# A change to a kernel

A Trainium2 kernel in raw Bass. Each change is traced through the code before it is run; then its result is given, and at the end why.

## The inputs

From the reference program:

~~~python
kernel_name = 'mk_adaln_ffn_d1_seqx_r2_54912a'
_drawn_inputs = setup_inputs
def setup_inputs(seed: int=0):
    np.random.seed(seed)
    _w = jnp.asarray
    def _rec_inputs():
        import jax
        import jax.numpy as jnp
        _rk = jax.random.key(seed)
        x = -7.109e-05 + 0.9999 * jax.random.normal(jax.random.fold_in(_rk, 1), (8, 512, 512), jnp.float32)
        _lenS = 512 - jax.random.randint(jax.random.fold_in(_rk, 7), (8,), 0, max(1, 512 // 4) + 1, jnp.int32)
        _lenS2 = 512 - jax.random.randint(jax.random.fold_in(_rk, 8), (8,), 0, max(1, 512 // 4) + 1, jnp.int32)
        cond_512 = 0.0061147 + 1.02565 * jax.random.normal(jax.random.fold_in(_rk, 11), (8, 256), jnp.float32)
        return (x, cond_512)
    x, cond_512 = _rec_inputs()
    def _L0_cond_setup():
        import jax, jax.numpy as jnp
        import numpy as np
        W_DIM = 256
        CLAMP = 256.0
        key = jax.random.key(seed)
        ks = jax.random.split(key, 6)
        B, L, C = (8, 4096, 512)
        return {'x': jax.random.normal(ks[0], (B, L, C), dtype=jnp.float32), 'w': jax.random.normal(ks[1], (B, W_DIM), dtype=jnp.float32), 'weight': jax.random.normal(ks[2], (C, C), dtype=jnp.float32), 'bias': jax.random.normal(ks[3], (C,), dtype=jnp.float32), 'affine_w': jax.random.normal(ks[4], (C, W_DIM), dtype=jnp.float32), 'affine_b': jnp.ones((C,), dtype=jnp.float32)}
    _L0_cond_all = _L0_cond_setup()
    _L0_cond_in = {k: v for k, v in _L0_cond_all.items() if k in ('weight', 'bias', 'affine_w', 'affine_b')}
    del _L0_cond_all
    def _L0_ffn_setup():
        import jax, jax.numpy as jnp
        import numpy as np
        from math import ceil
        CAPACITY_FACTOR = 2.0
        MIN_CAPACITY = 4
        key = jax.random.key(seed)
        ks = jax.random.split(key, 4)
        B, S, D, Di, E = (4, 1024, 512, 2048, 8)
        x = jax.random.normal(ks[0], (B, S, D), dtype=jnp.float32)
        Wr = jax.random.normal(ks[1], (D, E), dtype=jnp.float32) * D ** (-0.5)
        W1 = jax.random.normal(ks[2], (E, D, Di), dtype=jnp.float32) * D ** (-0.5)
        b1 = jnp.zeros((E, Di), dtype=jnp.float32)
        W2 = jax.random.normal(ks[3], (E, Di, D), dtype=jnp.float32) * Di ** (-0.5)
        b2 = jnp.zeros((E, D), dtype=jnp.float32)
        return {'x': x, 'Wr': Wr, 'W1': W1, 'b1': b1, 'W2': W2, 'b2': b2}
    _L0_ffn_all = _L0_ffn_setup()
    _L0_ffn_in = {k: v for k, v in _L0_ffn_all.items() if k in ('Wr', 'W1', 'b1', 'W2', 'b2')}
    del _L0_ffn_all
    return {'x': x, 'cond_512': cond_512, 'L0_cond_weight': _L0_cond_in['weight'], 'L0_cond_bias': _L0_cond_in['bias'], 'L0_cond_affine_w': _L0_cond_in['affine_w'], 'L0_cond_affine_b': _L0_cond_in['affine_b'], 'L0_ffn_Wr': _L0_ffn_in['Wr'], 'L0_ffn_W1': _L0_ffn_in['W1'], 'L0_ffn_b1': _L0_ffn_in['b1'], 'L0_ffn_W2': _L0_ffn_in['W2'], 'L0_ffn_b2': _L0_ffn_in['b2']}
def setup_inputs(seed=0):
    import zlib
    import numpy as np
    out = dict(_drawn_inputs(seed))
    spreads = {'L0_cond_affine_b': (1.0, 0.2), 'L0_ffn_b1': (0.0, 0.272), 'L0_ffn_b2': (0.0, 0.1)}
    factors = {}
    for name, (base, spread) in spreads.items():
        noise = np.random.default_rng([zlib.crc32(name.encode()), seed]).standard_normal(out[name].shape)
        drawn = base * np.exp(spread * noise) if base else spread * noise
        out[name] = jnp.asarray(drawn.astype(out[name].dtype))
    for name, factor in factors.items():
        out[name] = (out[name] * factor).astype(out[name].dtype)
    return out
~~~

## The kernel

This version passes the check below. Parts that the changes do not touch are left out, as marked.

~~~python
import concourse.bass as bass
from concourse import mybir
from contextlib import ExitStack
def adaln_moe_kernel(nc, xT, x, condT, WT, biasT, affWT, affbT, WrT, W1, b1T, W2, b2, out):
    f32 = mybir.dt.float32
    f32r = mybir.dt.float32r
    bf16 = mybir.dt.bfloat16
    i32 = mybir.dt.int32
    u32 = mybir.dt.uint32
    u16 = mybir.dt.uint16
    ALU = mybir.AluOpType
    ACT = mybir.ActivationFunctionType
    AX = mybir.AxisListType
    NB = 8
    NT = 32
    E = 8
    K = 1024
    NU = 2 * E
    NJ = 16
    NBLK = NU * NJ
    CLAMP = 256.0
    y_d = nc.dram_tensor("y_rows", (NT * 128, 1024), u16, kind="Internal").ap()
    ctx = ExitStack()
    with ctx:
        def sb(name, shape, dt):
            return ctx.enter_context(nc.sbuf_tensor(name, shape, dt))
        def sem(name):
            return ctx.enter_context(nc.semaphore(name))
        R = sb("Rraw", [128, NJ, 1024], f32)
        W1S = sb("W1S", [128, 3, 2, 512], f32r)
        W2S = sb("W2S", [128, 3, 2, 512], f32r)
        XT = sb("XT", [128, 2, 2, 4, 512], f32r)
        HS = sb("HS", [128, 3, 2, 512], f32r)
        HF = sb("HF", [128, 2, 512], f32)
        XR = sb("XR", [128, 4, 1024], u16)
        XU = sb("XU", [128, 4, 8, 128], u16)
        XF = sb("XF", [128, 2, 512], f32)
        YH = sb("YH", [128, 4, 512], f32r)
        YL = sb("YL", [128, 4, 512], f32r)
        OB = sb("OB", [128, 4, 512], f32)
        B2 = sb("B2", [128, 2, 512], f32)
        OH = sb("OH", [128, 2, 8, 128], bf16)
        RH = sb("RH", [128, 5, NT, 8], bf16)
        V = sb("V", [128, 5, NT, 8], bf16)
        HM = sb("HM", [128, NT, 8], bf16)
        S = sb("S", [128, NT, E], f32)
        S2 = sb("S2", [128, 256], f32)
        slo = sb("slo", [128, NT, E], i32)
        shi = sb("shi", [128, NT, E], i32)
        ident = sb("ident", [128, 128], f32)
        io128 = sb("io128", [128, 128], f32)
        BO = sb("BO", [128, 128], bf16)
        TRI = sb("TRI", [128, 128], bf16)
        b1 = sb("b1", [128, E * NJ], f32)
        idx = sb("idx", [128, E, 8], u32)
        G = sb("G", [128, E, 8], f32)
        cand = sb("cand", [128, 1], i32)
        clo = sb("clo", [128, 1], i32)
        chi = sb("chi", [128, 1], i32)
        cnt = sb("cnt", [128, 1], bf16)
        r1 = sb("r1", [128, 4], bf16)
        affb = sb("affb", [128, 4], f32)
        biasc = sb("biasc", [128, 4], f32)
        wr = sb("wr", [128, 4, E], f32)
        IR = sb("IR", [128, 128], f32r)
        RW = sb("RW", [128, 4, 2 * E], f32r)
        L1 = sb("L1", [2 * E, 512], f32)
        PS = sb("PS", [2 * E, E], f32)
        BOS = sb("BOS", [128, 128], bf16)
        KR = sb("KR", [1, 128], bf16)
        KC = sb("KC", [1, 2], bf16)
        cT = sb("cT", [128, 2, NB], f32)
# ... lines 73 to 80 left out
        def slot2(s):
            return R[:, s:s + 2, :].rearrange("p s n -> p (s n)").rearrange("p (c n) -> p c n", c=4)
        XB = [slot2(14), slot2(12)]
        YT = [slot2(10), slot2(8)]
        WTraw = slot2(6)
        WSQ = slot2(4)
        AWT = R[:, 2, :].rearrange("p (k n) -> p k n", k=2)
        SC = OB[:, :, :].rearrange("p c n -> p (c n)")
        sg, se, mg, me, junk = (SC[:, 256 * i:256 * i + 256] for i in range(5))
        S2h = SC[:, 1280:1408].bitcast(bf16)
        sa = YH[:, 0, 0:256]
        sbq = YH[:, 1, 0:256]
        sr = R[:, 5, 0:256]
        sr2 = R[:, 5, 256:512]
        XW = XF[:, :, :].rearrange("p a n -> p (a n)")
        taken = [0]
        def early(dims, dt):
            n = 1
            for d in dims:
                n *= d
            words = (n + 1) // 2 if dt == bf16 else n
            v = XW[:, taken[0]:taken[0] + words]
            taken[0] += words
            v = v if dt == f32 else v.bitcast(dt)
            v = v[:, 0:n]
            if len(dims) == 2:
                v = v.rearrange("p (a b) -> p a b", a=dims[0])
            return v
# ... lines 109 to 117 left out
        TT = early([11, 8], i32)
        C0 = early([8], i32)
        CN = early([8, 8], i32)
# ... lines 121 to 124 left out
        sw0 = early([2, NT], f32)
        sl0 = early([NT], i32)
        ON = early([128], bf16)
        OS = early([128], bf16)
        DT = early([128], bf16)
        ones = sb("ones", [1, 128], bf16)
        kmag = sb("kmag", [1, 2, 128], bf16)
        Jt = sb("Jt", [128, 128], i32)
        BBt = ctx.enter_context(nc.psum_tensor("BBt", [128, 4, 512], f32))
        Pt = ctx.enter_context(nc.psum_tensor("Pt", [128, 4, 512], f32))
        BB = [BBt[:, i, :] for i in range(4)]
        TB, IB = Pt[:, 0, :], Pt[:, 1, :]
        AB = [Pt[:, 2, :], Pt[:, 3, :]]
        YP = [R[:, 4:6, :].rearrange("p s n -> p (s n)").bitcast(u16).rearrange("p (t k n) -> p t k n", t=4, k=8),
              XU[:, :, :, :]]
        def planes(b, h, c):
            return YP[b % 2][:, :, 4 * h + c, :]
        def words(b, c):
            return YT[b % 2][:, c, :].bitcast(u16).rearrange("p (t n h) -> p t n h", t=4, h=2)
        def wt(hl, c):
            return W1S[:, c, hl, :] if c < 3 else W2S[:, 0, hl, :]
        def halves(n):
            return XF[:, n % 2, :].bitcast(u16).rearrange("p (n h) -> p n h", h=2)
        def onehot(e, q):
            if e == 0 and q >= 2:
                return HF[:, q - 2, :].bitcast(bf16).rearrange("p (k n) -> p k n", k=8)
            return OH[:, q % 2, :, :]
        def x_block(u, t):
            return 10 + t if u == 1 else 6 + 2 * t
        def asf(ap):
            return ap.bitcast(f32)
        s_c = {n: sem(f"s_c_{n}") for n in ("aff", "small", "bias", "b1")}
        s_wt = [sem(f"s_wt{c}") for c in range(4)]
        s_x0 = [sem(f"s_x0{c}") for c in range(4)]
        s_x = [sem(f"s_x{i}") for i in range(2)]
        s_id = sem("s_id")
        s_cst = sem("s_cst")
        s_sp = sem("s_sp")
        s_sty = sem("s_sty")
        s_wsq = sem("s_wsq")
        s_dp = sem("s_dp")
# ... lines 166 to 188 left out
        s_xt = [sem(f"s_xt{i}") for i in range(4)]
# ... lines 190 to 196 left out
        s_cnt = sem("s_cnt")
# ... lines 198 to 207 left out
        s_v = sem("s_v")
# ... lines 209 to 233 left out
        def _(eng):
# ... lines 235 to 244 left out
            def load_w(e, j):
                eng.dma_start(R[:, j, 0:512], W1[e, j]).then_inc(s_raw[j], 16)
                eng.dma_start(R[:, j, 512:1024], W2[e, j]).then_inc(s_raw[j], 16)
            def load_b2(e):
                eng.dma_start(B2[:, e % 2, :], b2[e:e + 1, :].broadcast_to([128, 512])).then_inc(s_b2[e % 2], 16)
            load_w(0, 0)
            load_w(0, 1)
            load_b2(0)
            load_b2(1)
            def y_rows(b):
                eng.wait_ge(s_pu, 4 * (b + 1))
                eng.wait_ge(s_pl, 4 * (b + 1))
                for t in range(4):
                    if b:
                        eng.wait_ge(s_yd[t], 16 * b)
                    eng.dma_start_transpose(XR[:, t, :].rearrange("p (k n) -> p k n", k=8),
                                            YP[b % 2][:, t, :, :].rearrange("p k n -> p (k n)")).then_inc(s_rt[t], 16)
            def y_store(b):
                for t in range(4):
                    n = 4 * b + t
                    eng.wait_ge(s_rt[t], 16 * (b + 1))
                    eng.dma_start(y_d[128 * n:128 * n + 128, :], XR[:, t, :]).then_inc(s_yd[t], 16)
# ... lines 267 to 283 left out
            def transposes(u):
                for t in range(4):
                    n = 4 * (u - 1) + t
                    eng.wait_ge(s_gat[t], 16 * (u + 1))
                    if u:
                        eng.wait_ge(s_it, n + 1)
                        eng.wait_ge(s_il, n + 1)
                    eng.dma_start_transpose(XU[:, t, :, :], XR[:, t, :]).then_inc(s_xt[t], 16)
            transposes(0)
            for j in range(3, 6):
# ... lines 294 to 310 left out
        def _(eng):
            eng.memset(ident[:, :], 0.0).then_inc(s_p, 1)
            eng.wait_ge(s_p, 1)
            eng.affine_select(out=ident[:, :], in_=ident[:, :], compare_op=ALU.not_equal, fill=1.0,
                              base=0, pattern=[[-1, 128]], channel_multiplier=1).then_inc(s_id, 1)
            eng.memset(gtab[:, :], 0.0).then_inc(s_cst, 1)
            eng.iota(io128[:, :], pattern=[[1, 128]], base=0, channel_multiplier=0,
                     allow_small_or_imprecise_dtypes=True).then_inc(s_cst, 1)
            eng.iota(Jt[:, :], pattern=[[1, 128]], base=128, channel_multiplier=-1).then_inc(s_cst, 1)
            eng.iota(V[:, 0, :, :], pattern=[[0, 256]], base=0, channel_multiplier=1,
                     allow_small_or_imprecise_dtypes=True).then_inc(s_cst, 1)
            eng.iota(V[:, 1, :, :], pattern=[[128, NT], [0, 8]], base=0, channel_multiplier=0,
                     allow_small_or_imprecise_dtypes=True).then_inc(s_cst, 1)
            eng.memset(PS[:, :], 0.0).then_inc(s_p, 1)
            eng.wait_ge(s_p, 2)
# ... lines 326 to 328 left out
            eng.affine_select(out=PS[:, :], in_=PS[:, :], compare_op=ALU.not_equal, fill=1.0,
                              base=-E, pattern=[[-1, E]], channel_multiplier=1).then_inc(s_cst, 1)
            eng.memset(KR[:, :], 2.0 ** 64).then_inc(s_cst, 1)
            eng.memset(KC[:, 0:1], -float(K)).then_inc(s_cst, 1)
            eng.memset(ones[:, :], 1.0).then_inc(s_cst, 1)
            eng.memset(ON[:, :], 1.0).then_inc(s_cst, 1)
# ... lines 335 to 337 left out
            eng.memset(kmag[:, 1, :], -1.0).then_inc(s_cst, 1)
            eng.memset(KC[:, 1:2], 0.5).then_inc(s_cst, 1)
            Sf = S[:, :, :].rearrange("p t e -> p (t e)")
            Vf = [V[:, i, :, :].rearrange("p t e -> p (t e)") for i in range(5)]
# ... lines 342 to 355 left out
            eng.tensor_tensor(RH[:, :, :, :], V[:, :, :, 0:1].broadcast_to([128, 5, NT, 8]),
                              HM[:, None, :, :].broadcast_to([128, 5, NT, 8]), ALU.mult).then_inc(s_R, 1)
            def gather(u):
                eng.wait_ge(s_idx, u // 2 + 1)
                for t in range(4):
                    c = 4 * (u % 2) + t
                    if u:
                        eng.wait_ge(s_xt[t], 16 * u)
                    eng.indirect_dma_start(
                        XR[:, t, :], None, y_d[:, :],
                        bass.IndirectOffsetOnAxis(idx[:, u // 2, c:c + 1], 0),
                        bounds_check=NT * 128 - 1, oob_is_err=True).then_inc(s_gat[t], 16)
            def scatter(u):
                if u == 0:
# ... lines 370 to 372 left out
                for t in range(4):
                    c = 4 * (u % 2) + t
                    eng.wait_ge(s_ob, 4 * u + t + 1)
                    eng.indirect_dma_start(
                        out[:, :], bass.IndirectOffsetOnAxis(idx[:, u // 2, c:c + 1], 0),
                        OB[:, t, :], None,
                        bounds_check=NT * 128 - 1, oob_is_err=True,
                        compute_op=ALU.add).then_inc(s_sc, 16)
            for i in range(4):
                eng.wait_ge(s_yd[i], 16 * 8)
# ... lines 383 to 391 left out
        def _(eng):
            def xm_hi(b, cs):
                eng.wait_ge(s_x[b % 2], 16 * ((b + 1) // 2))
                if b >= 2:
                    eng.wait_ge(s_cp, 4 * (b - 1))
                for c in cs:
                    eng.activation(XT[:, b % 2, 0, c, :], XB[b % 2][:, c, :], ACT.Copy,
                                   scale=sty[:, c, b:b + 1]).then_inc(s_xmh, 1)
            def evac(b, o):
                eng.wait_ge(s_cp, 4 * b + o + 1)
                if b >= 2:
                    eng.wait_ge(s_yl, 4 * (b - 1))
                eng.activation(YT[b % 2][:, o, :], BB[o][:, :], ACT.Identity,
                               scale=dco[:, o, b:b + 1], bias=biasc[:, o:o + 1]).then_inc(s_ce, 1)
            def y_hi(b, c):
                if b and c == 0:
                    eng.wait_ge(s_rp, b)
                eng.wait_ge(s_cl, 4 * b + c + 1)
                eng.activation(YH[:, c, :], YT[b % 2][:, c, :], ACT.Copy).then_inc(s_yh, 1)
            def upper(b, c):
                if b >= 2 and c == 0:
                    for t in range(4):
                        eng.wait_ge(s_rt[t], 16 * (b - 1))
                eng.wait_ge(s_cl, 4 * b + c + 1)
                eng.activation(planes(b, 0, c), words(b, c)[:, :, :, 1], ACT.Copy).then_inc(s_pu, 1)
            def l1(b):
                eng.wait_ge(s_rp, b + 1)
                if b:
                    eng.wait_ge(s_lt, b)
                eng.activation(L1[:, :], (TB, IB)[b % 2][0:2 * E, :], ACT.Copy).then_inc(s_l1, 1)
            def exps(b):
                eng.wait_ge(s_lg, b + 1)
                eng.activation(ex[:, :, :], lg[:, :, :], ACT.Exp).then_inc(s_ex, 1)
# ... lines 425 to 434 left out
            eng.activation(RW[:, :, 0:E], wr[:, :, :], ACT.Copy).then_inc(s_wr, 1)
            eng.wait_ge(s_id, 1)
            eng.activation(IR[:, :], ident[:, :], ACT.Copy).then_inc(s_idr, 1)
            eng.wait_ge(s_dvv, 1)
            eng.activation(dsq[:, :, :], dv[:, :, :], ACT.Sqrt).then_inc(s_dsq, 1)
# ... lines 440 to 468 left out
            def w1_hi(i):
                j = i % NJ
                eng.wait_ge(s_raw[j], 32 * (i // 32 + 1))
                if i >= 3:
                    eng.wait_ge(s_A, i - 2)
                elif i < 3:
                    eng.wait_ge(s_cp, 4 * NB)
                eng.activation(W1S[:, i % 3, 0, :], R[:, j, 0:512], ACT.Copy).then_inc(s_w1h, 1)
            def w2_hi(i):
                j = i % NJ
                eng.wait_ge(s_raw[j], 32 * (i // 32 + 1))
                if i >= 3:
                    eng.wait_ge(s_B, i - 2)
                eng.activation(W2S[:, i % 3, 0, :], R[:, j, 512:1024], ACT.Copy).then_inc(s_w2h, 1)
            def x_upper(u, t):
                n = 4 * u + t
                eng.wait_ge(s_xt[t], 16 * (u + 1))
                if n >= 2:
                    eng.wait_ge(s_xl, n - 1)
                eng.activation(halves(n)[:, :, 1], XU[:, t, 0:4, :].rearrange("p c n -> p (c n)"),
                               ACT.Copy).then_inc(s_it, 1)
            def x_hi(u, t):
                n = 4 * u + t
                eng.wait_ge(s_it, n + 1)
                eng.wait_ge(s_il, n + 1)
                if u >= 2:
                    eng.wait_ge(s_A, NJ * (u - 1))
                eng.activation(XT[:, u % 2, 0, :, 128 * t:128 * t + 128],
                               XF[:, n % 2, :].rearrange("p (c n) -> p c n", c=4), ACT.Copy).then_inc(s_xh, 1)
# ... lines 498 to 504 left out
            for i in range(NBLK):
# ... lines 506 to 514 left out
                eng.activation(HF[:, i % 2, :], AB[i % 2][:, :], ACT.Gelu, bias=bias)
                eng.activation(HS[:, i % 3, 0, :], AB[i % 2][:, :], ACT.Gelu, bias=bias).then_inc(s_g, 1)
                u, j = i // NJ, i % NJ
                for t in range(4):
# ... lines 519 to 524 left out
        def _(eng):
            chain = [0]
            def link(ins):
                chain[0] += 1
                ins.then_inc(s_v, 1)
                eng.wait_ge(s_v, chain[0])
            eng.wait_ge(s_c["aff"], 48)
            def style(c):
                eng.wait_ge(s_sp, c + 1)
                eng.scalar_tensor_tensor(sty[:, c, :], (TB, IB, *AB)[c][:, 0:8], 1.0 / 16.0,
                                         affb[:, c:c + 1].broadcast_to([128, NB]), ALU.mult, ALU.add).then_inc(s_sty, 1)
            def xm_lo_chunk(b, c):
                eng.wait_ge(s_xmh, 4 * b + c + 1)
                eng.scalar_tensor_tensor(XT[:, b % 2, 1, c, :], XB[b % 2][:, c, :], sty[:, c, b:b + 1],
                                         asf(XT[:, b % 2, 0, c, :]), ALU.mult, ALU.subtract).then_inc(s_xml, 1)
# ... lines 540 to 553 left out
            def xm_lo(b, cs):
                eng.wait_ge(s_x[b % 2], 16 * ((b + 1) // 2))
                for c in cs:
                    xm_lo_chunk(b, c)
# ... lines 558 to 573 left out
            eng.tensor_scalar(dv[:, :, :], TB[:, 0:32].rearrange("p (c b) -> p c b", c=4), 1e-8, None,
                              ALU.add).then_inc(s_dvv, 1)
            eng.wait_ge(s_dsq, 1)
            link(eng.reciprocal(dr[:, :, :], dsq[:, :, :]))
# ... lines 578 to 581 left out
            def clip(b, o):
                eng.wait_ge(s_ce, 4 * b + o + 1)
                yv = YT[b % 2][:, o, :]
                eng.tensor_scalar(yv, yv, -CLAMP, CLAMP, ALU.max, ALU.min).then_inc(s_cl, 1)
            def y_lo(b, c):
                eng.wait_ge(s_yh, 4 * b + c + 1)
                eng.tensor_tensor(YL[:, c, :], YT[b % 2][:, c, :], asf(YH[:, c, :]),
                                  ALU.subtract).then_inc(s_yl, 1)
            def lower(b, c):
                if b >= 2 and c == 0:
                    for t in range(4):
                        eng.wait_ge(s_rt[t], 16 * (b - 1))
                eng.wait_ge(s_cl, 4 * b + c + 1)
                eng.tensor_copy(planes(b, 1, c), words(b, c)[:, :, :, 0]).then_inc(s_pl, 1)
            def softmax(q):
# ... lines 597 to 606 left out
                eng.tensor_tensor(S[:, 4 * q:4 * q + 4, :], ex[:, :, :],
                                  rs[:, :, None].broadcast_to([128, 4, E]), ALU.mult).then_inc(s_S, 1)
            for b in range(NB):
                clip(b, 0)
# ... lines 611 to 634 left out
            C0f, CNf = C0[:, :].bitcast(f32), CN[:, :, :].bitcast(f32)
            link(eng.tensor_copy(C0[:, :], TT[:, 0, :]))
            for m in range(10):
                link(eng.tensor_tensor(ge0[:, :, :], S0[:, None, :].broadcast_to([128, 7, NT]),
                                       C0f[:, 1:8, None].broadcast_to([128, 7, NT]), ALU.is_ge))
                with nc.allow_low_precision(reason="counts up to 32 are exact"):
                    eng.tensor_reduce(cnt0[:, :], ge0[:, :, :], AX.X, ALU.add).then_inc(s_cnt0, 1)
                eng.tensor_tensor(CN[:, :, :], C0[:, :, None].broadcast_to([128, 8, 8]),
                                  TT[:, m + 1:m + 2, :].broadcast_to([128, 8, 8]), ALU.bitwise_or).then_inc(s_v, 1)
                chain[0] += 1
                eng.wait_ge(s_pc0, m + 1)
                eng.wait_ge(s_v, chain[0])
                link(eng.tensor_tensor(CNf[:, 1:8, :], (IB, AB[0])[m % 2][:, 0:7, None].broadcast_to([128, 7, 8]),
                                       CNf[:, 1:8, :], ALU.min))
                link(eng.tensor_reduce(C0f, CNf.rearrange("p i j -> p j i"), AX.X, ALU.max))
            eng.tensor_scalar(mge[:, 0, :], S0, C0f[:, 0:1], None, ALU.is_gt)
            eng.tensor_scalar(mge[:, 1, :], S0, C0f[:, 0:1], None, ALU.is_equal).then_inc(s_m0, 1)
            eng.wait_ge(s_rk0, 1)
            tot, rk = AB[1][:, 0:2 * NT], AB[1][:, 2 * NT:4 * NT]
            link(eng.tensor_tensor_scan(sc0[:, :], tot, sw0.rearrange("p k t -> p (k t)"), 0.0, ALU.add, ALU.add))
            link(eng.tensor_tensor(sw0[:, :, :].rearrange("p k t -> p (k t)"), sc0[:, :], rk, ALU.add))
            link(eng.tensor_tensor(sw0[:, :, :], sw0[:, :, :], mge[:, :, :], ALU.mult))
            link(eng.scalar_tensor_tensor(sl0[:, :], sw0[:, 0, :], -1.0, sw0[:, 1, :], ALU.add, ALU.add))
            eng.tensor_scalar(slo0[:, :], sl0[:, :], 127, None, ALU.bitwise_and)
            link(eng.tensor_scalar(shi0[:, :], sl0[:, :], 7, None, ALU.arith_shift_right))
            def prepare():
                eng.memset(cand[:, :], 1 << 29)
                eng.wait_ge(s_s2t, 1)
                link(eng.tensor_copy(S2[:, :], TB[:, 0:256]))
                link(eng.tensor_copy(S2h.bitcast(u16), S2[:, :].bitcast(u16)[:, 1::2]))
            def count(n):
                bit = 29 - n
                src, dst = (S2h, junk[:, 0:128].bitcast(bf16)) if bit >= 16 else (S2[:, :], junk)
                eng.tensor_scalar(dst, src, cand[:, :].bitcast(f32), None, ALU.is_ge, ALU.add,
                                  accum_out=cnt[:, :]).then_inc(s_cnt, 1)
                half = (1 << (bit - 1)) if bit else 0
                eng.tensor_scalar(clo[:, :], cand[:, :], 1 << bit, half, ALU.bitwise_xor, ALU.bitwise_or)
                eng.tensor_scalar(chi[:, :], cand[:, :], half, None, ALU.bitwise_or).then_inc(s_v, 1)
                chain[0] += 1
            def select(n):
                eng.wait_ge(s_pc, n + 1)
                eng.wait_ge(s_v, chain[0])
                link(eng.tensor_scalar(cand[:, :].bitcast(f32), (IB, TB)[n % 2][:, 0:1], clo[:, :].bitcast(f32),
                                       chi[:, :].bitcast(f32), ALU.max, ALU.min))
            thr = cand[:, :].bitcast(f32)
            def ranks():
                for h in range(2):
                    q = slice(128 * h, 128 * h + 128)
                    eng.tensor_scalar(mg[:, q], S2[:, q], thr, None, ALU.is_gt, ALU.add, accum_out=r1[:, h:h + 1])
                    last = eng.tensor_scalar(me[:, q], S2[:, q], thr, None, ALU.is_equal, ALU.add,
                                             accum_out=r1[:, 2 + h:3 + h])
                last.then_inc(s_rr, 1)
                eng.wait_ge(s_rr, 1)
                for h in range(2):
                    q = slice(128 * h, 128 * h + 128)
                    eng.tensor_tensor_scan(sg[:, q], mg[:, q], mg[:, q], 0.0, ALU.add, ALU.max)
                    last = eng.tensor_tensor_scan(se[:, q], me[:, q], me[:, q], 0.0, ALU.add, ALU.max)
                link(last)
            def offsets():
                eng.wait_ge(s_off, 1)
                for h in range(2):
                    q = slice(128 * h, 128 * h + 128)
                    eng.scalar_tensor_tensor(sa[:, q], sg[:, q], IB[:, h:h + 1], mg[:, q], ALU.add, ALU.mult)
                    eng.scalar_tensor_tensor(sbq[:, q], se[:, q], IB[:, 2 + h:3 + h], me[:, q],
                                             ALU.add, ALU.mult).then_inc(s_slot, 1)
            def slots():
                eng.wait_ge(s_slt, 1)
                bits = TB[:, 0:256].bitcast(i32)
                eng.tensor_scalar(slo[:, :, :].rearrange("p t e -> p (t e)"), bits, 127, None, ALU.bitwise_and)
                link(eng.tensor_scalar(shi[:, :, :].rearrange("p t e -> p (t e)"), bits, 0x7FFFFF, 7,
                                       ALU.bitwise_and, ALU.arith_shift_right))
            def search_1(i):
                if 2 <= i <= 14:
                    select(2 * i - 1)
                    count(2 * i)
                if i == 15:
                    select(29)
                    ranks()
                if i == 16:
                    slots()
            def search_2(i):
                if 2 <= i <= 14:
                    select(2 * i)
                    count(2 * i + 1)
                if i == 15:
                    offsets()
            def build_rhs(e):
                if e:
                    eng.wait_ge(s_im, 4 * e)
                hi = shi[:, :, e:e + 1] if e else shi0[:, :, None]
                eng.tensor_tensor(HM[:, :, :], hi.broadcast_to([128, NT, 8]),
                                  io128[:, None, 0:8].broadcast_to([128, NT, 8]), ALU.is_equal).then_inc(s_hm, 1)
                if e == 0:
                    return
                eng.wait_ge(s_hm, e + 1)
                eng.tensor_tensor(RH[:, :, :, :], V[:, :, :, e:e + 1].broadcast_to([128, 5, NT, 8]),
                                  HM[:, None, :, :].broadcast_to([128, 5, NT, 8]), ALU.mult).then_inc(s_R, 1)
            def build_oh(e, q):
                n = 4 * e + q
                if n >= 4:
                    eng.wait_ge(s_im, n - 1)
                eng.tensor_tensor(onehot(e, q),
                                  (slo[:, 8 * q:8 * q + 8, e:e + 1] if e else
                                   slo0[:, 8 * q:8 * q + 8, None]).broadcast_to([128, 8, 128]),
                                  io128[:, None, :].broadcast_to([128, 8, 128]), ALU.is_equal).then_inc(s_oh, 1)
            def finish_idx(e):
                eng.wait_ge(s_im, 4 * e + 4)
                v = IB[:, 0:40].rearrange("p (v h) -> p h v", v=5)
                with nc.allow_low_precision(reason="token numbers below 4096 are exact"):
                    eng.tensor_reduce(idx[:, e, :], v[:, :, 0:2], AX.X, ALU.add).then_inc(s_idx, 1)
                eng.tensor_reduce(G[:, e, :], v[:, :, 2:5], AX.X, ALU.add).then_inc(s_imc, 1)
            build_rhs(0)
            for q in range(4):
                build_oh(0, q)
            finish_idx(0)
            def w1_lo(i):
                eng.wait_ge(s_w1h, i + 1)
                eng.tensor_tensor(W1S[:, i % 3, 1, :], R[:, i % NJ, 0:512], asf(W1S[:, i % 3, 0, :]),
                                  ALU.subtract).then_inc(s_w1l, 1)
            def w2_lo(i):
                eng.wait_ge(s_w2h, i + 1)
                eng.tensor_tensor(W2S[:, i % 3, 1, :], R[:, i % NJ, 512:1024], asf(W2S[:, i % 3, 0, :]),
                                  ALU.subtract).then_inc(s_w2l, 1)
            def x_lower(u, t):
                n = 4 * u + t
                eng.wait_ge(s_xt[t], 16 * (u + 1))
                if n >= 2:
                    eng.wait_ge(s_xh, n - 1)
                    eng.wait_ge(s_xl, n - 1)
                eng.tensor_copy(halves(n)[:, :, 0], XU[:, t, 4:8, :].rearrange("p c n -> p (c n)")).then_inc(s_il, 1)
            def x_lo(u, t):
                n = 4 * u + t
                eng.wait_ge(s_xh, n + 1)
                q = slice(128 * t, 128 * t + 128)
                eng.tensor_tensor(XT[:, u % 2, 1, :, q], XF[:, n % 2, :].rearrange("p (c n) -> p c n", c=4),
                                  asf(XT[:, u % 2, 0, :, q]), ALU.subtract).then_inc(s_xl, 1)
            def evac_add(u):
                e = u // 2
                eng.wait_ge(s_b2[e % 2], 16 * (e // 2 + 1))
                if u:
                    eng.wait_ge(s_sc, 64 * u)
                for t in range(4):
                    if t < 3:
                        eng.wait_ge(s_Bt, 3 * u + t + 1)
                    else:
                        eng.wait_ge(s_B, NJ * (u + 1))
                    eng.tensor_tensor(OB[:, t, :], BB[t][:, :], B2[:, e % 2, :], ALU.add).then_inc(s_ev, 1)
                    if u == NU - 1:
                        evac_mul(u, t)
            def evac_mul(u, t):
                e = u // 2
                eng.wait_ge(s_imc, e + 1)
                c = 4 * (u % 2) + t
                eng.wait_ge(s_ev, 4 * u + t + 1)
                eng.tensor_scalar(OB[:, t, :], OB[:, t, :], G[:, e, c:c + 1], None, ALU.mult).then_inc(s_ob, 1)
            w1_lo(0)
            w1_lo(1)
            prepare()
            count(0)
            for n in range(1, 4):
                select(n - 1)
                count(n)
            for t in range(4):
                x_lower(0, t)
                x_lo(0, t)
            for i in range(NBLK + 2):
                if i + 2 < NBLK:
                    w1_lo(i + 2)
                search_1(i)
                if i < NBLK:
                    w2_lo(i)
                    eng.wait_ge(s_g, i + 1)
                    eng.tensor_tensor(HS[:, i % 3, 1, :], HF[:, i % 2, :], asf(HS[:, i % 3, 0, :]),
                                      ALU.subtract).then_inc(s_hl, 1)
                search_2(i)
                u, j = i // NJ, i % NJ
                if u >= 1 and j == 1:
                    evac_add(u - 1)
                if u >= 1 and j == 2 and i < NBLK:
                    for t in range(4):
                        evac_mul(u - 1, t)
                for t in range(4):
                    if u + 1 < NU and j == x_block(u, t) + 1:
                        x_lo(u + 1, t)
                for t in range(4):
                    if u + 1 < NU and j == x_block(u, t):
                        x_lower(u + 1, t)
                if u == 1:
                    if j == 0:
                        build_rhs(1)
                    if 3 <= j <= 6:
                        build_oh(1, j - 3)
                    if j == 8:
                        finish_idx(1)
                if u % 2 == 0 and 0 < u < NU - 2:
                    e = u // 2 + 1
                    if j == 3:
                        build_rhs(e)
                    if j in (3, 5, 7, 9):
                        build_oh(e, (j - 3) // 2)
                    if j == 13:
                        finish_idx(e)
        @block.tensor
        def _(eng):
            mm = nc.tensor.matmul
            eng.wait_ge(s_c["aff"], 48)
            for c in range(4):
                for k in range(2):
                    last = mm((TB, IB, *AB)[c][:, 0:8], AWT[:, k, 128 * c:128 * c + 128], cT[:, k, :],
                              start=(k == 0), stop=(k == 1))
                last.then_inc(s_sp, 1)
            def demod(n):
                o, c = n // 4, n % 4
                if n == 0:
                    eng.wait_ge(s_wsq, 1)
                    eng.wait_ge(s_sty, 5)
                mm(TB[:, 8 * o:8 * o + 8], WSQ[:, c, 128 * o:128 * o + 128], sty2[:, c, :],
                   start=(c == 0), stop=(c == 3)).then_inc(s_dp, 1)
            def cond(b, o, cs):
                if b and cs[0] == 0:
                    eng.wait_ge(s_ce, 4 * (b - 1) + o + 1)
                for c in cs:
                    if o == 0:
                        eng.wait_ge(s_xmh, 4 * b + c + 1)
                        eng.wait_ge(s_xml, 4 * b + c + 1)
                    for n, (a, d) in enumerate(((0, 0), (0, 1), (1, 0))):
                        last = mm(BB[o][:, :], wt(a, c)[:, 128 * o:128 * o + 128], XT[:, b % 2, d, c, :],
                                  start=(c == 0 and n == 0), stop=(c == 3 and n == 2))
                if cs[-1] == 3:
                    last.then_inc(s_cp, 1)
# ... lines 865 to 891 left out
            def router_t(b):
                if b == 0:
                    eng.wait_ge(s_cst, 15)
                if b >= 2:
                    eng.wait_ge(s_lg, b - 1)
                eng.wait_ge(s_l1, b + 1)
                for t in range(4):
                    last = mm(AB[b % 2][:, E * t:E * t + E], L1[:, 128 * t:128 * t + 128], PS[:, :],
                              start=True, stop=True)
                last.then_inc(s_lt, 1)
            cond0()
# ... lines 903 to 911 left out
            for m in range(10):
                pc = (IB, AB[0])[m % 2][:, 0:7]
                for i in range(2):
                    mm(pc, KR[:, :], KC[:, i:i + 1].broadcast_to([1, 7]), start=(i == 0), stop=False)
                eng.wait_ge(s_cnt0, m + 1)
                mm(pc, OS[:, :], cnt0[:, :], start=False, stop=True).then_inc(s_pc0, 1)
            eng.wait_ge(s_m0, 1)
            mk = mge[:, :, :].rearrange("p k t -> p (k t)")
            mm(AB[1][:, 0:2 * NT], ON[:, :], mk, start=True, stop=True)
            mm(AB[1][:, 2 * NT:4 * NT], DT[:, :], mk, start=True, stop=True).then_inc(s_rk0, 1)
            def to_rows():
                for h in range(2):
                    last = nc.tensor.transpose(TB[:, 128 * h:128 * h + 128],
                                               S[:, 16 * h:16 * h + 16, :].rearrange("p t e -> p (t e)"),
                                               ident[:, :])
                last.then_inc(s_s2t, 1)
            def count(n):
                if n == 0:
                    eng.wait_ge(s_imc, 1)
                pc = (IB, TB)[n % 2][:, 0:1]
                for i in range(2):
                    mm(pc, KR[:, :], KC[:, i:i + 1], start=(i == 0), stop=False)
                eng.wait_ge(s_cnt, n + 1)
                mm(pc, BOS[:, :], cnt[:, :], start=False, stop=True).then_inc(s_pc, 1)
            def offsets():
                eng.wait_ge(s_rr, 1)
                mm(IB[:, 0:4], TRI[:, :], r1[:, 0:4], start=True, stop=False)
                mm(IB[:, 1:4:2], BO[:, :], r1[:, 0:4:2], start=False, stop=False)
                mm(IB[:, 2:4], BO[:, :], r1[:, 0:1].broadcast_to([128, 2]), start=False, stop=False)
                mm(IB[:, 2:4], BO[:, :], r1[:, 1:2].broadcast_to([128, 2]), start=False, stop=True).then_inc(s_off, 1)
            def slots():
                for h in range(2):
                    for n in range(2):
                        mm(TB[:, 128 * h:128 * h + 128], ones[:, :], kmag[:, n, :], start=(n == 0), stop=False)
                    eng.wait_ge(s_slot, h + 1)
                    for n, v in enumerate((sa, sbq)):
                        last = mm(TB[:, 128 * h:128 * h + 128], v[:, 128 * h:128 * h + 128], IR[:, :],
                                  start=False, stop=(n == 1))
                last.then_inc(s_slt, 1)
            def search_1(i):
                if 2 <= i <= 14:
                    count(2 * i)
                if i == 15:
                    offsets()
            def search_2(i):
                if 2 <= i <= 14:
                    count(2 * i + 1)
                if i == 15:
                    slots()
            def lists(e, q):
                if q == 0:
                    eng.wait_ge(s_R, e + 1)
                    if e:
                        eng.wait_ge(s_imc, e)
                eng.wait_ge(s_oh, 4 * e + q + 1)
                for k in range(8):
                    t = 8 * q + k
                    last = mm(IB[:, 0:40].rearrange("p (v h) -> p v h", v=5), onehot(e, q)[:, k, :],
                              RH[:, :, t, :], start=(t == 0), stop=(t == NT - 1))
                last.then_inc(s_im, 1)
            def A(i):
                u = i // NJ
                if i % NJ == 0:
                    eng.wait_ge(s_xh, 4 * u + 4)
                    eng.wait_ge(s_xl, 4 * u + 4)
                if i >= 2:
                    eng.wait_ge(s_g, i - 1)
                eng.wait_ge(s_w1h, i + 1)
                eng.wait_ge(s_w1l, i + 1)
                for c in range(4):
                    for n, (a, d) in enumerate(((0, 0), (0, 1), (1, 0))):
                        last = mm(AB[i % 2][:, :], W1S[:, i % 3, a, 128 * c:128 * c + 128], XT[:, u % 2, d, c, :],
                                  start=(c == 0 and n == 0), stop=(c == 3 and n == 2))
                last.then_inc(s_A, 1)
            def A_pair(i, t):
                eng.wait_ge(s_xh, t + 2)
                eng.wait_ge(s_w1h, i + 1)
                eng.wait_ge(s_w1l, i + 1)
                q = slice(128 * t, 128 * t + 256)
                order = [(c, a, 0) for c in range(4) for a in range(2)] + [(c, 0, 1) for c in range(4)]
                for n, (c, a, d) in enumerate(order):
                    if n == 8:
                        eng.wait_ge(s_xl, t + 2)
                    last = mm(AB[i][:, q], W1S[:, i, a, 128 * c:128 * c + 128], XT[:, 0, d, c, q],
                              start=(n == 0), stop=(n == 11))
                if t == 2:
                    last.then_inc(s_A, 1)
            def B_last():
                for i in (NBLK - 2, NBLK - 1):
                    eng.wait_ge(s_w2h, i + 1)
                    eng.wait_ge(s_w2l, i + 1)
                    eng.wait_ge(s_g, i + 1)
                    eng.wait_ge(s_hl, i + 1)
                for t in range(4):
                    for i in (NBLK - 2, NBLK - 1):
                        for n, (a, d) in enumerate(((0, 0), (0, 1), (1, 0))):
                            last = mm(BB[t][:, :], HS[:, i % 3, a, 128 * t:128 * t + 128], W2S[:, i % 3, d, :],
                                      start=False, stop=(i == NBLK - 1 and n == 2))
                    if t < 3:
                        last.then_inc(s_Bt, 1)
                last.then_inc(s_B, 2)
            def B(i):
                u, j = i // NJ, i % NJ
                eng.wait_ge(s_w2h, i + 1)
                eng.wait_ge(s_w2l, i + 1)
                eng.wait_ge(s_g, i + 1)
                eng.wait_ge(s_hl, i + 1)
                for t in range(4):
                    if j == 0 and u:
                        eng.wait_ge(s_ev, 4 * (u - 1) + t + 1)
                    for n, (a, d) in enumerate(((0, 0), (0, 1), (1, 0))):
                        last = mm(BB[t][:, :], HS[:, i % 3, a, 128 * t:128 * t + 128], W2S[:, i % 3, d, :],
                                  start=(j == 0 and n == 0), stop=(j == NJ - 1 and n == 2))
                    if j == NJ - 1 and t < 3:
                        last.then_inc(s_Bt, 1)
                last.then_inc(s_B, 1)
            for q in range(4):
                lists(0, q)
            to_rows()
            for n in range(4):
                count(n)
            for t in (0, 2):
                A_pair(0, t)
                A_pair(1, t)
            for i in range(2, NBLK + 1):
                if i < NBLK:
                    A(i)
                search_1(i)
                u, j = i // NJ, i % NJ
                if u % 2 == 0 and 0 < u < NU - 2 and j in (5, 7, 9, 11):
                    lists(u // 2 + 1, (j - 5) // 2)
                if u == 1 and 4 <= j <= 7:
                    lists(1, j - 4)
                if i == NBLK:
                    B_last()
                else:
                    B(i - 2)
                search_2(i)
_OUT = (8, 512, 512)
def kernel(x, cond_512, L0_cond_weight, L0_cond_bias, L0_cond_affine_w, L0_cond_affine_b, L0_ffn_Wr,
           L0_ffn_W1, L0_ffn_b1, L0_ffn_W2, L0_ffn_b2):
    import numpy as np
    import concourse.bacc as bacc
    from concourse import mybir
    from concourse.bass_utils import run_bass_kernel_spmd
    def chunks(a, n):
        a = np.asarray(a)
        return np.ascontiguousarray(a.reshape(n, 128, -1).transpose(1, 0, 2))
    x = np.asarray(x)
    arrays = {
        "xT": np.ascontiguousarray(x.reshape(8, 512, 4, 128).transpose(0, 3, 2, 1)),
        "x": np.ascontiguousarray(x.reshape(4096, 512)),
        "condT": chunks(np.asarray(cond_512).T, 2),
        "WT": chunks(np.asarray(L0_cond_weight).T, 4),
        "biasT": np.ascontiguousarray(np.asarray(L0_cond_bias).reshape(4, 128).T),
        "affWT": chunks(np.asarray(L0_cond_affine_w).T, 2),
        "affbT": np.ascontiguousarray(np.asarray(L0_cond_affine_b).reshape(4, 128).T),
        "WrT": chunks(L0_ffn_Wr, 4),
        "W1": np.ascontiguousarray(
            np.asarray(L0_ffn_W1).reshape(8, 4, 128, 16, 128).transpose(0, 3, 2, 1, 4)).reshape(8, 16, 128, 512),
        "b1T": np.ascontiguousarray(np.asarray(L0_ffn_b1).reshape(8, 16, 128).transpose(2, 0, 1)).reshape(128, 128),
        "W2": np.ascontiguousarray(np.asarray(L0_ffn_W2).reshape(8, 16, 128, 512)),
        "b2": np.ascontiguousarray(np.asarray(L0_ffn_b2)),
    }
    nc = bacc.Bacc("TRN2", target_bir_lowering=False, num_devices=1)
    f32 = mybir.dt.float32
    args = {n: nc.dram_tensor(f"in_{n}", a.shape, f32, kind="ExternalInput").ap() for n, a in arrays.items()}
    out = nc.dram_tensor("out_0", (4096, 512), f32, kind="ExternalOutput").ap()
    adaln_moe_kernel(nc, out=out, **args)
    r = run_bass_kernel_spmd(nc, [{f"in_{n}": a for n, a in arrays.items()}], core_ids=[0])
    return r.results[0]["out_0"].reshape(_OUT)
~~~

## The check

Each version is built for the chip and then run in the instruction-level simulator with its race detector on. The run must end, and the outputs must be finite and agree with the reference within bounds. A version can fail by a data race, a semaphore race, a deadlock, NaN or inf, wrong values, a read of memory that it has not written, or a refusal by the build. The simulator fills memory that was never written with NaN and refuses most reads of bytes that still belong to an earlier tile.

## Change 1, to the kernel above

~~~diff
--- before.py
+++ after.py
@@ -54,10 +54,9 @@
         b1 = sb("b1", [128, E * NJ], f32)
         idx = sb("idx", [128, E, 8], u32)
         G = sb("G", [128, E, 8], f32)
-        cand = sb("cand", [128, 1], i32)
-        clo = sb("clo", [128, 1], i32)
-        chi = sb("chi", [128, 1], i32)
-        cnt = sb("cnt", [128, 1], bf16)
+        cand = sb("cand", [128, 4], i32)
+        cnext = sb("cnext", [128, 4, 4], i32)
+        cnt = sb("cnt", [128, 3], bf16)
         r1 = sb("r1", [128, 4], bf16)
         affb = sb("affb", [128, 4], f32)
         biasc = sb("biasc", [128, 4], f32)
@@ -150,7 +149,7 @@
                 return HF[:, q - 2, :].bitcast(bf16).rearrange("p (k n) -> p k n", k=8)
             return OH[:, q % 2, :, :]
         def x_block(u, t):
-            return 10 + t if u == 1 else 6 + 2 * t
+            return (11, 12, 12, 13)[t] if u == 1 else 6 + 2 * t
         def asf(ap):
             return ap.bitcast(f32)
         s_c = {n: sem(f"s_c_{n}") for n in ("aff", "small", "bias", "b1")}
@@ -657,26 +656,32 @@
             link(eng.scalar_tensor_tensor(sl0[:, :], sw0[:, 0, :], -1.0, sw0[:, 1, :], ALU.add, ALU.add))
             eng.tensor_scalar(slo0[:, :], sl0[:, :], 127, None, ALU.bitwise_and)
             link(eng.tensor_scalar(shi0[:, :], sl0[:, :], 7, None, ALU.arith_shift_right))
+            candf, cnextf = cand[:, :].bitcast(f32), cnext[:, :, :].bitcast(f32)
             def prepare():
-                eng.memset(cand[:, :], 1 << 29)
+                for k in range(4):
+                    eng.memset(cand[:, k:k + 1], k << 28)
                 eng.wait_ge(s_s2t, 1)
                 link(eng.tensor_copy(S2[:, :], TB[:, 0:256]))
                 link(eng.tensor_copy(S2h.bitcast(u16), S2[:, :].bitcast(u16)[:, 1::2]))
             def count(n):
-                bit = 29 - n
-                src, dst = (S2h, junk[:, 0:128].bitcast(bf16)) if bit >= 16 else (S2[:, :], junk)
-                eng.tensor_scalar(dst, src, cand[:, :].bitcast(f32), None, ALU.is_ge, ALU.add,
-                                  accum_out=cnt[:, :]).then_inc(s_cnt, 1)
-                half = (1 << (bit - 1)) if bit else 0
-                eng.tensor_scalar(clo[:, :], cand[:, :], 1 << bit, half, ALU.bitwise_xor, ALU.bitwise_or)
-                eng.tensor_scalar(chi[:, :], cand[:, :], half, None, ALU.bitwise_or).then_inc(s_v, 1)
+                step = 1 << (28 - 2 * n)
+                fine = step < 1 << 16
+                for k in range(1, 4):
+                    dst = (junk, sg, se)[k - 1]
+                    last = eng.tensor_scalar(dst if fine else dst[:, 0:128].bitcast(bf16), S2[:, :] if fine else S2h, candf[:, k:k + 1], None, ALU.is_ge, ALU.add,
+                                             accum_out=cnt[:, k - 1:k])
+                last.then_inc(s_cnt, 1)
+                for k in range(4):
+                    last = eng.tensor_scalar(cnext[:, :, k], cand[:, :], k * (step >> 2), None, ALU.bitwise_or)
+                last.then_inc(s_v, 1)
                 chain[0] += 1
             def select(n):
                 eng.wait_ge(s_pc, n + 1)
                 eng.wait_ge(s_v, chain[0])
-                link(eng.tensor_scalar(cand[:, :].bitcast(f32), (IB, TB)[n % 2][:, 0:1], clo[:, :].bitcast(f32),
-                                       chi[:, :].bitcast(f32), ALU.max, ALU.min))
-            thr = cand[:, :].bitcast(f32)
+                link(eng.tensor_tensor(cnextf[:, 1:4, :], (IB, TB)[n % 2][:, 0:3, None].broadcast_to([128, 3, 4]),
+                                       cnextf[:, 1:4, :], ALU.min))
+                link(eng.tensor_reduce(candf, cnextf.rearrange("p i j -> p j i"), AX.X, ALU.max))
+            thr = candf[:, 0:1]
             def ranks():
                 for h in range(2):
                     q = slice(128 * h, 128 * h + 128)
@@ -703,21 +708,17 @@
                 eng.tensor_scalar(slo[:, :, :].rearrange("p t e -> p (t e)"), bits, 127, None, ALU.bitwise_and)
                 link(eng.tensor_scalar(shi[:, :, :].rearrange("p t e -> p (t e)"), bits, 0x7FFFFF, 7,
                                        ALU.bitwise_and, ALU.arith_shift_right))
-            def search_1(i):
+            def search(i):
                 if 2 <= i <= 14:
-                    select(2 * i - 1)
-                    count(2 * i)
+                    select(i - 1)
+                    count(i)
                 if i == 15:
-                    select(29)
+                    select(14)
                     ranks()
                 if i == 16:
+                    offsets()
+                if i == 17:
                     slots()
-            def search_2(i):
-                if 2 <= i <= 14:
-                    select(2 * i)
-                    count(2 * i + 1)
-                if i == 15:
-                    offsets()
             def build_rhs(e):
                 if e:
                     eng.wait_ge(s_im, 4 * e)
@@ -791,22 +792,20 @@
             w1_lo(1)
             prepare()
             count(0)
-            for n in range(1, 4):
-                select(n - 1)
-                count(n)
+            select(0)
+            count(1)
             for t in range(4):
                 x_lower(0, t)
                 x_lo(0, t)
             for i in range(NBLK + 2):
                 if i + 2 < NBLK:
                     w1_lo(i + 2)
-                search_1(i)
                 if i < NBLK:
                     w2_lo(i)
                     eng.wait_ge(s_g, i + 1)
                     eng.tensor_tensor(HS[:, i % 3, 1, :], HF[:, i % 2, :], asf(HS[:, i % 3, 0, :]),
                                       ALU.subtract).then_inc(s_hl, 1)
-                search_2(i)
+                search(i)
                 u, j = i // NJ, i % NJ
                 if u >= 1 and j == 1:
                     evac_add(u - 1)
@@ -820,11 +819,11 @@
                     if u + 1 < NU and j == x_block(u, t):
                         x_lower(u + 1, t)
                 if u == 1:
-                    if j == 0:
+                    if j == 3:
                         build_rhs(1)
-                    if 3 <= j <= 6:
-                        build_oh(1, j - 3)
-                    if j == 8:
+                    if 4 <= j <= 7:
+                        build_oh(1, j - 4)
+                    if j == 9:
                         finish_idx(1)
                 if u % 2 == 0 and 0 < u < NU - 2:
                     e = u // 2 + 1
@@ -837,6 +836,9 @@
         @block.tensor
         def _(eng):
             mm = nc.tensor.matmul
+            eng.wait_ge(s_id, 1)
+            for n in range(7):
+                mm(BB[0][:, 0:128], ident[:, :], ident[:, :], start=True, stop=True)
             eng.wait_ge(s_c["aff"], 48)
             for c in range(4):
                 for k in range(2):
@@ -928,9 +930,9 @@
             def count(n):
                 if n == 0:
                     eng.wait_ge(s_imc, 1)
-                pc = (IB, TB)[n % 2][:, 0:1]
+                pc = (IB, TB)[n % 2][:, 0:3]
                 for i in range(2):
-                    mm(pc, KR[:, :], KC[:, i:i + 1], start=(i == 0), stop=False)
+                    mm(pc, KR[:, :], KC[:, i:i + 1].broadcast_to([1, 3]), start=(i == 0), stop=False)
                 eng.wait_ge(s_cnt, n + 1)
                 mm(pc, BOS[:, :], cnt[:, :], start=False, stop=True).then_inc(s_pc, 1)
             def offsets():
@@ -948,15 +950,12 @@
                         last = mm(TB[:, 128 * h:128 * h + 128], v[:, 128 * h:128 * h + 128], IR[:, :],
                                   start=False, stop=(n == 1))
                 last.then_inc(s_slt, 1)
-            def search_1(i):
-                if 2 <= i <= 14:
-                    count(2 * i)
-                if i == 15:
+            def search(i):
+                if 3 <= i <= 15:
+                    count(i - 1)
+                if i == 16:
                     offsets()
-            def search_2(i):
-                if 2 <= i <= 14:
-                    count(2 * i + 1)
-                if i == 15:
+                if i == 17:
                     slots()
             def lists(e, q):
                 if q == 0:
@@ -1028,25 +1027,27 @@
             for q in range(4):
                 lists(0, q)
             to_rows()
-            for n in range(4):
+            for n in range(2):
                 count(n)
+            eng.wait_ge(s_xt[0], 16)
+            for n in range(8):
+                mm(AB[0][:, :], IR[:, :], YH[:, n % 4, :], start=True, stop=True)
             for t in (0, 2):
                 A_pair(0, t)
                 A_pair(1, t)
             for i in range(2, NBLK + 1):
                 if i < NBLK:
                     A(i)
-                search_1(i)
+                search(i)
                 u, j = i // NJ, i % NJ
                 if u % 2 == 0 and 0 < u < NU - 2 and j in (5, 7, 9, 11):
                     lists(u // 2 + 1, (j - 5) // 2)
-                if u == 1 and 4 <= j <= 7:
-                    lists(1, j - 4)
+                if u == 1 and 5 <= j <= 8:
+                    lists(1, j - 5)
                 if i == NBLK:
                     B_last()
                 else:
                     B(i - 2)
-                search_2(i)
 _OUT = (8, 512, 512)
 def kernel(x, cond_512, L0_cond_weight, L0_cond_bias, L0_cond_affine_w, L0_cond_affine_b, L0_ffn_Wr,
            L0_ffn_W1, L0_ffn_b1, L0_ffn_W2, L0_ffn_b2):
~~~

### Trace

1. Hunks in order.
- H1: `cand` [128,4] i32, `cnext` [128,4,4] i32, `cnt` [128,3] bf16; `clo`, `chi` go.
- H2: `x_block(1,t)` becomes 11,12,12,13; moves `x_lower`, `x_lo` and the ACT users; XF, XU, s_il, s_it, s_xh, s_xl.
- H3: vector `prepare`, `count`, `select` become a radix-4 search; `junk`, `sg`, `se`, `cnt`, `cnext`, IB/TB[:,0:3], s_cnt, s_v, s_pc.
- H4: vector `search(i)`: ranks at 15, offsets at 16, slots at 17.
- H5: vector prelude shortened; `search(i)` after the `s_hl` subtract.
- H6: `build_rhs(1)` j=3, `build_oh(1)` j=4..7, `finish_idx(1)` j=9.
- H7: seven PE matmuls into BB[0][:,0:128] after `s_id`.
- H8: PE `count` writes three columns.
- H9: PE `search(i)`: count(i-1) at 3..15, offsets 16, slots 17.
- H10: eight PE matmuls IR x YH into AB[0]; `lists(1)` at j=5..8.

2. H1. The growth is under 100 bytes per partition; no sum is needed.

3. H3, values. Rounds n=0..14 have step 2^28 down to 2^0: 30 bits, as the old bits 29..0. `k * (step >> 2)` is 0 at n=14, so `thr` is the chosen candidate. `pc` is (count - 1024 + 0.5) times 2^64; `min` keeps `cnextf[:, i, :]` when positive, and row 0 always survives the `max`. `fine` is false for n=0..6 (step 2^16 and above), where candidates have zero low halves and S2h suffices. Immediates are `k * 2^m`, k at most 3, exact. The structure mirrors the expert-0 search on C0/CN. Semaphores: 15 vector counts, PE counts 0,1 and 2..14, selects 0, 1..13 and 14. They match.

4. H3, same-engine order. The Trainium skill, page "VectorE: DVE Perf Modes", warns that a read after a write on DVE needs a semaphore. `cand` memsets are followed by two `link`s before `count(0)`. `select` waits `s_v` at `chain[0]`, raised by the last `cnext` write, and links both instructions. The three counts write different `dst` and different `cnt` columns. After count(14), `sg` and `se` are rewritten next in `ranks()`, after the links of select(14). `cnt` in count(n+1) is rewritten after `s_pc` n+1, which sits on the matmul that reads it.

5. H8, banks. PE count(n) writes bank n%2, last read by select(n-2). For n=2 at i=3: A(3) waits `s_w1l` 4, and w1_lo(3) at vector i=1 follows select(0). For n=i-1: A(i) needs w1_lo(i), issued at vector iteration i-2, after select(i-4) and before select(i-3). The bank of count(i-1) was read by select(i-3), issued at vector iteration i-2 after w1_lo(i). What covers it? The first two `mm(pc, KR, ...)` come before `wait_ge(s_cnt, n + 1)`, so `s_cnt` does not. The last PE waits are A(i): `s_w1l` i+1, and B(i-3): `s_hl` i-2, raised at vector iteration i-3.

6. Real numbers, i=3, n=2, IB. Its last reader is select(0), in the prelude: covered, as step 5 says, since select(i-3) = select(0) lies before the loop. i=4, n=3, TB: last reader select(1), vector iteration 2, placed after w1_lo(4) and `s_hl` 3. PE history: count(2) at i=3 waited `s_cnt` 3. Vector count(2) is issued in iteration 2 directly after select(1) and its links. So PE knows select(1) finished through the previous round's `s_cnt` wait. In general count(n-1) waits `s_cnt` n, raised after select(n-2). The gap suspected in step 5 is closed by that wait. For n=1, `s_cnt` 1 follows the TB copy in `prepare`.

7. H4, H9. PE offsets (i=16) writes IB after `s_rr`, which follows select(14), IB's last reader. PE slots (i=17) writes TB, last read by select(13), before vector count(14), which `s_cnt` 15 covered. `lists(1,0)` at i=21 writes IB and waits `s_imc` 1, `s_R` 2 and `s_oh` 5; build_oh(1,0) at vector i=20 follows vector offsets at 16.

8. Deadlock in the search. PE count(i-1) at i needs vector iteration i-1, which needs `s_g` i, from A(i-1): earlier. Vector select(i-1) at i needs PE iteration i through A(i), which needs w1_lo(i), two iterations back. Vector slots at 17 needs PE A(17), B(14), `s_slot` from vector 16. PE B(16) at i=18 needs `s_ev`, from evac_add at vector 17 after slots: one direction only. build_oh(1,2) at 22 waits `s_im` 5, PE i=21; build_oh(1,3) at 23 waits 6, PE i=22; finish_idx at 25 waits 8, PE i=24. No cycle.

9. Moved reads against evac_add(0). `sg`, `se`, `mg`, `me` alias OB. evac_add(0) writes OB at vector i=17. Vector offsets reads them at i=16; its `s_slot` increments reach PE slots, `s_slt`, and vector slots waits on that before evac_add. `ranks` at 15 is further back. Ordered. `sa`, `sbq` in YH are written at vector 16, after `s_off`, which PE raises later than the H10 reads.

10. H2, vector queue for unit 2 (u=1), n=8..11. j=11: x_lower(2,0). j=12: x_lo(2,0), then x_lower(2,1), then x_lower(2,2). `x_lo` runs at `x_block + 1`, so x_lo(2,1) and x_lo(2,2) both come at j=13. x_lower(2,2) has n=10 and waits `s_xh` 9 and `s_xl` 9. Units 0 and 1 raise `s_xl` to 8; x_lo(2,0) makes 9, earlier in the queue. Met. j=13: x_lo(2,1) gives 10, x_lo(2,2) 11; x_lower(2,3), n=11, waits 10. Met. j=14: x_lo(2,3) gives 12, needed by A(32).

11. H2, ACT side. The body of `for t in range(4)` in the ACT loop is left out. Printed waits: x_upper n=10 needs `s_xl` 9, so x_hi(2,0) earlier; x_hi(2,1) needs `s_il` 10; x_hi(2,2) needs `s_il` 11, raised at vector j=12, which needs only x_hi(2,0). With x_upper before x_hi for each t and t ascending, these resolve. XF slot n%2: n=8 and 10 share slot 0, guarded by `s_xl` 9. Supply: idx at i=25, gather(2) then transposes(2) wait `s_it`, `s_il` of unit 1, long done.

12. H7. fp32 `ident` operands in SBUF, output 128 fp32 in PSUM, after `s_id` 1. BB[0]'s next writer is PE itself; cond0 is partly left out, and `cond` starts with `start=(c == 0 and n == 0)`. The Trainium skill, page "TensorE: Matmul & The Clock Gate", states matmuls start and end in program order.

13. H10. IR and YH are f32r; `y_hi` writes all four YH chunks in the first phase, IR comes from ACT under `s_idr`; router, the reader of YH, is partly left out. All y_hi precede the last softmax and the search that `s_cnt` follows. AB[0]'s last vector reader is the `min` at m=9, linked, before `s_cnt` 2, which count(1) waited. A_pair(0,0) restarts columns 0:256 with `start=(n == 0)`; A_pair(0,2) clears the bank bits after the first group is finished. `s_xt[0]` 16 is also waited by x_lower(0,0), and its next increment needs `s_il` 1. A value of 16 means the first transpose only.

14. Weighing. No certain fault is found. The riskiest new accesses are the early `KR` matmuls into IB/TB, closed by the previous round's `wait_ge(s_cnt, n + 1)`, and the doubled block 12 in `x_block`, closed by `s_xl` 9 from x_lo(2,0). Remaining doubt lies in the left-out ACT and gather order. The version should pass.

Verdict before the run: it passes the check (chance of passing: 72 in 100).

### Result

The version passed the check.

## Why change 1 passed

A near version failed with a data race:

~~~text
RaceCondition: Single-core race (core 0)
WRITE(OB) without proper synchronization with prior op WRITE(OB) which is DVE instruction #276, but this WRITE is only synchronized with DVE instructions through #275.
Prior Instruction I-5516 : DVE TensorScalarPtr wait:S[s_v]>=81 out=[dt.bfloat16@OB_set+2048:[[4096, 128], [1, 256]], dt.bfloat16@cnt_set:[[3, 128], [1, 1]]] in=[dt.bfloat16@OB_set+2560:[[4096, 128], [1, 256]], dt.float32@cand_set+1:[[4, 128], [1, 1]]] op0=AluOpType.is_ge reverse0=False op1=AluOpType.add reverse1=False apply_transpose=False is_tensor_scalar_addr=False is_scalar_tensor_tensor=False is_tensor_tensor_scan=False negate_second_output=False 
[cut]
~~~

From that version to this one:

~~~diff
--- before.py
+++ after.py
@@ -666,7 +666,8 @@
             def count(n):
                 step = 1 << (28 - 2 * n)
-                src, dst = (S2h, junk[:, 0:128].bitcast(bf16)) if step >= 1 << 16 else (S2[:, :], junk)
+                fine = step < 1 << 16
                 for k in range(1, 4):
-                    last = eng.tensor_scalar(dst, src, candf[:, k:k + 1], None, ALU.is_ge, ALU.add,
+                    dst = (junk, sg, se)[k - 1]
+                    last = eng.tensor_scalar(dst if fine else dst[:, 0:128].bitcast(bf16), S2[:, :] if fine else S2h, candf[:, k:k + 1], None, ALU.is_ge, ALU.add,
                                              accum_out=cnt[:, k - 1:k])
                 last.then_inc(s_cnt, 1)
~~~

The weakest place is the three comparisons that vector `count(n)` now issues back to back in `for k in range(1, 4)`. No wait lies between them; only `last.then_inc(s_cnt, 1)` follows.

In the near version all three wrote one `dst`: `junk[:, 0:128].bitcast(bf16)` while `step >= 1 << 16`, and `junk` after that. The message names a WRITE(OB) unsynchronised with the prior WRITE(OB), DVE instruction #276, I-5516. That instruction is the k=1 comparison: scalar `cand_set+1`, output `OB_set+2048` in bf16 elements, which is fp32 column 1024, where `junk` starts. The second writer is cut off, but it is synchronised only through #275, so no wait lies between the two writes. The repair changes only where the comparisons write, so the second writer is a later comparison of the same round.

The rule comes from the message: the detector wants proper synchronization (a wait or an explicit drain) between two DVE writes to the same bytes. The Trainium skill, page "VectorE: DVE Perf Modes", warns only about read after write on one engine. It does not state this write-after-write rule, and `dst` is a discarded output.

`dst = (junk, sg, se)[k - 1]` keeps this version right: columns 1024, 0 and 256 of `SC` are disjoint. Between rounds, `select` waits on `s_pc`, which follows `s_cnt`, and on `s_v`, then links. The same waits in select(14) precede the `sg` and `se` scans in `ranks()`. The old kernel also wrote `junk`, but once per round, with `select`'s waits in between. The pass settles nothing about the chip.

The trace in hindsight. Step 4 decided it: "The three counts write different `dst` and different `cnt` columns". The near version already had the different `cnt` columns and lacked the different `dst`. Step 14 did not rank it among the riskiest accesses.

Step 5 is false in "the bank of count(i-1) was read by select(i-3), issued at vector iteration i-2 after w1_lo(i)" for i=3 only: select(0) stands in the prelude, as step 6 corrects. Step 5's "issued at vector iteration i-2, after select(i-4)" likewise holds only from i=4.

Steps 11, 12 and 13 rested on left-out lines (ACT loop body, cond0, router); step 11 assumed the x_upper/x_hi order. The pass settles those doubts and the gather order, for the simulator.

To carry over. When a change turns one DVE instruction into a loop of several with no wait between them, list every output of each, including throwaway `dst` operands beside `accum_out`, and check that they are disjoint or separated by a covering semaphore wait or an explicit drain.
